# A change to a kernel

A Trainium2 kernel in raw Bass. Each change is traced through the code before it is run; then its result is given, and at the end why.

## The inputs

From the reference program:

~~~python
kernel_name = 'mk_macaron_d1_jaxref_r4_fb0402'
_drawn_inputs = setup_inputs
def setup_inputs(seed: int=0):
    np.random.seed(seed)
    _w = jnp.asarray
    def _L0_attn_setup():
        import jax, jax.numpy as jnp
        import numpy as np
        DIM_EMB = 256
        NUM_HEADS = 16
        DIM_HEAD = DIM_EMB // NUM_HEADS
        key = jax.random.key(seed)
        k1, k2, k3 = jax.random.split(key, 3)
        x = jax.random.normal(k1, (4, 512, DIM_EMB), dtype=jnp.float32)
        w_qkv = jax.random.normal(k2, (3 * NUM_HEADS * DIM_HEAD, DIM_EMB), dtype=jnp.float32) * DIM_EMB ** (-0.5)
        w_out = jax.random.normal(k3, (DIM_EMB, NUM_HEADS * DIM_HEAD), dtype=jnp.float32) * (NUM_HEADS * DIM_HEAD) ** (-0.5)
        return {'x': x, 'w_qkv': w_qkv, 'w_out': w_out}
    _L0_attn_in = _L0_attn_setup()
    def _L0_ffn_setup():
        import jax, jax.numpy as jnp
        import numpy as np
        BLOCK = 16
        _GRID = jnp.array([0.0, 0.5, 1.0, 1.5, 2.0, 3.0, 4.0, 6.0], dtype=jnp.float32)
        _MID = jnp.array([0.25, 0.75, 1.25, 1.75, 2.5, 3.5, 5.0], dtype=jnp.float32)
        def fp4_quant_dequant(x):
            shape = x.shape
            xb = x.reshape(shape[:-1] + (shape[-1] // BLOCK, BLOCK))
            scale = jnp.max(jnp.abs(xb), axis=-1, keepdims=True) / 6.0
            scale = jnp.maximum(scale, jnp.float32(1e-12))
            xn = xb / scale
            idx = jnp.searchsorted(_MID, jnp.abs(xn))
            q = _GRID[idx] * jnp.sign(xn) * scale
            return q.reshape(shape)
        def fp4_linear(x, w):
            xq = fp4_quant_dequant(x)
            wq = fp4_quant_dequant(w)
            return jnp.einsum('bsk,nk->bsn', xq, wq)
        key = jax.random.key(seed)
        k1, k2, k3, k4 = jax.random.split(key, 4)
        H, I = (256, 704)
        x = jax.random.normal(k1, (4, 1024, H), dtype=jnp.float32)
        w_gate = jax.random.normal(k2, (I, H), dtype=jnp.float32) * 0.02
        w_up = jax.random.normal(k3, (I, H), dtype=jnp.float32) * 0.02
        w_down = jax.random.normal(k4, (H, I), dtype=jnp.float32) * 0.02
        return {'x': x, 'w_gate': w_gate, 'w_up': w_up, 'w_down': w_down}
    _L0_ffn_in = _L0_ffn_setup()
    _d = {'L0_attn_x': _L0_attn_in['x'], 'L0_attn_w_qkv': _L0_attn_in['w_qkv'], 'L0_attn_w_out': _L0_attn_in['w_out'], 'L0_ffn_w_gate': _L0_ffn_in['w_gate'], 'L0_ffn_w_up': _L0_ffn_in['w_up'], 'L0_ffn_w_down': _L0_ffn_in['w_down']}
    _x0 = _d['L0_attn_x']
    _d['L0_attn_x'] = jax.random.normal(jax.random.fold_in(jax.random.key(seed), 1), (4, 2048, 256), dtype=_x0.dtype)
    del _x0
    return _d
def setup_inputs(seed=0):
    import zlib
    import numpy as np
    out = dict(_drawn_inputs(seed))
    spreads = {}
    factors = {}
    for name, (base, spread) in spreads.items():
        noise = np.random.default_rng([zlib.crc32(name.encode()), seed]).standard_normal(out[name].shape)
        drawn = base * np.exp(spread * noise) if base else spread * noise
        out[name] = jnp.asarray(drawn.astype(out[name].dtype))
    for name, factor in factors.items():
        out[name] = (out[name] * factor).astype(out[name].dtype)
    return out
~~~

## The kernel

This version passes the check below. Parts that the changes do not touch are left out, as marked.

~~~python
from contextlib import ExitStack
import numpy as np
import concourse.bass as bass
from concourse import mybir
ALU = mybir.AluOpType
ACT = mybir.ActivationFunctionType
AX = mybir.AxisListType
F32 = mybir.dt.float32
BF16 = mybir.dt.bfloat16
I32 = mybir.dt.int32
P = 128
D = 256
I = 704
H = 16
DH = 16
B, S = 4, 2048
KT = S // P
NT = B * KT
KD = D // P
FC = 6
BLK = 16
HW = I // 2
LAST = I - (FC - 1) * P
# ... lines 24 to 28 left out
def blocks_of(ap):
    return ap.rearrange("p (b k) -> p b k", k=BLK)
def spread(scale, width):
    return scale.unsqueeze(2).broadcast_to([P, width // BLK, BLK])
# ... lines 33 to 42 left out
def batches(eng, body):
    body(0)
    with eng.Fori(1, B) as b:
        body(b)
PAIRS = 6 * DH
ROWS = PAIRS + 3
LOADS = 6
def load_head(sp, m, Q, K, n, loaded):
    for s, dst, order in ((0, Q, ((0, 3, True), (1, 2, True), (2, 1, True))),
                          (1, K, ((0, 3, False), (0, 2, False), (0, 1, False)))):
        row = 0
        src = m.qk_parts[s].rearrange("a (g d) t -> a g d t", d=DH)
        for part, times, same in order:
            if same:
                ap = src[part:part + 1, n].broadcast_to([times, DH, S])
            else:
                ap = src[part:part + times, n]
            sp.dma_start(dst[row:row + times * DH, :], ap).then_inc(loaded, 16)
            row += times * DH
class Memory:
    pass
def weights_phase(nc, m, x, w_qkv, w_out, w_gate, w_up, w_down):
    GU = 2 * I // P
    W1, W2 = GU * D, KD * I
    with ExitStack() as ctx:
        def sb(name, shape, dt=F32):
            return ctx.enter_context(nc.sbuf_tensor(name, shape, dt))
        def sem(name):
            return ctx.enter_context(nc.semaphore(name))
        raw = sb("w_raw", [P, W1 + W2])
        gu, dn = raw[:, 0:W1], raw[:, W1:W1 + W2]
        gu3 = gu.rearrange("p (r d) -> p r d", d=D)
        dn3 = dn.rearrange("p (r i) -> p r i", i=I)
        qkv_raw = sb("qkv_raw", [P, 6, D])
        out_raw = sb("out_raw", [P, KD, D])
        scaled = m.va[:, 0:W1 + W2]
        rounder = m.va[:, W1 + W2:2 * (W1 + W2)]
        NB = (W1 + W2) // BLK
        amax, scale, inv = (sb(n, [P, NB]) for n in ("w_amax", "w_scale", "w_inv"))
        ps = ctx.enter_context(nc.psum_tensor("w_ps", [P, 8, 512], F32))
        gate_loaded, ffn_loaded, proj_loaded = sem("gate_w_loaded"), sem("ffn_w_loaded"), sem("proj_w_loaded")
        half = I - (I // P) * P
        full = I // P
        x_loaded = [sem(f"x_loaded{b}") for b in range(B)]
        ident_zero, ident_ready = sem("ident_zero"), sem("ident_ready")
        dve_step = sem("w_dve_step")
        ROUNDERS = 8
        gu_quantised, dn_step = sem("gate_up_quantised"), sem("w_down_step")
        DN_STEPS = 3
        turned, kept = sem("w_turned"), sem("w_kept")
        jobs = []
        for k in range(KD):
            for r in range(0, 6, 4):
                n = min(4, 6 - r)
                jobs.append(([qkv_raw[:, r + j, k * P:(k + 1) * P] for j in range(n)],
                             m.w_qkvT[:, k, r * P:(r + n) * P], P))
            jobs.append(([out_raw[:, j, k * P:(k + 1) * P] for j in range(KD)], m.w_outT[:, k, :], P))
        first_quantised = len(jobs)
        for k in range(KD):
            for r in range(0, GU, 4):
                n = min(4, GU - r)
                jobs.append(([gu3[:, r + j, k * P:(k + 1) * P] for j in range(n)],
                             m.w_guT[:, k, r * P:(r + n) * P], P))
        first_down = len(jobs)
        for c in range(FC):
            rows = P if c < FC - 1 else LAST
            jobs.append(([dn3[:, j, c * P:c * P + rows] for j in range(KD)], m.w_dnT[0:rows, c, :], rows))
        with nc.Block() as block:
            @block.sync
            def _(sp):
                sp.dma_start(gu3[:, 0:full, :], w_gate[0:full * P, :].rearrange("(r p) d -> p r d", p=P)).then_inc(gate_loaded, 16)
                sp.dma_start(gu3[0:half, full, :], w_gate[full * P:I, :]).then_inc(ffn_loaded, 16)
                sp.dma_start(gu3[half:P, full, :], w_up[0:half, :]).then_inc(ffn_loaded, 16)
                sp.dma_start(gu3[:, full + 1:GU, :], w_up[half:I, :].rearrange("(r p) d -> p r d", p=P)).then_inc(ffn_loaded, 16)
                sp.dma_start(dn3, w_down.rearrange("(r p) i -> p r i", p=P)).then_inc(ffn_loaded, 16)
                sp.dma_start(qkv_raw[:], w_qkv.rearrange("(r p) d -> p r d", p=P)).then_inc(proj_loaded, 16)
                sp.dma_start(out_raw[:], w_out.rearrange("(r p) d -> p r d", p=P)).then_inc(proj_loaded, 16)
                for b in range(B):
                    sp.dma_start(m.x[:, b * KT:(b + 1) * KT, :], x[b].rearrange("(p k) d -> p k d", k=KT)).then_inc(x_loaded[b], 16)
            @block.gpsimd
            def _(pool):
                nc.gpsimd.memset(m.ident[:], 0.0).then_inc(ident_zero, 1)
                nc.gpsimd.memset(m.ident_bf[:], 0.0).then_inc(ident_zero, 1)
                pool.wait_ge(ident_zero, 2)
                for t in (m.ident, m.ident_bf):
                    nc.gpsimd.affine_select(out=t[:], in_=t[:], compare_op=ALU.not_equal, fill=1.0, base=0,
                                            pattern=[[-1, P]], channel_multiplier=1).then_inc(ident_ready, 1)
                s_dn, r_dn = scaled[:, W1:], rounder[:, W1:]
                pool.wait_ge(dve_step, ROUNDERS)
                nc.gpsimd.tensor_tensor(s_dn, s_dn, r_dn, ALU.add).then_inc(dn_step, 1)
                pool.wait_ge(dn_step, 1)
                nc.gpsimd.tensor_tensor(s_dn, s_dn, r_dn, ALU.subtract).then_inc(dn_step, 1)
                pool.wait_ge(dn_step, 2)
                nc.gpsimd.tensor_tensor(blocks_of(dn), blocks_of(s_dn), spread(scale[:, W1 // BLK:], W2), ALU.mult).then_inc(dn_step, 1)
            @block.tensor
            def _(pe):
                pe.wait_ge(ident_ready, 2)
                pe.wait_ge(proj_loaded, 32)
                for j, (pieces, _, rows) in enumerate(jobs):
                    if j == first_quantised:
                        pe.wait_ge(gu_quantised, 1)
                    if j == first_down:
                        pe.wait_ge(dn_step, DN_STEPS)
                    if j >= 8:
                        pe.wait_ge(kept, j - 7)
                    for k, piece in enumerate(pieces):
                        last = nc.tensor.transpose(ps[0:rows, j % 8, k * P:(k + 1) * P], piece, m.ident[:])
                    last.then_inc(turned, 1)
            @block.scalar
            def _(act):
                for j, (pieces, to, rows) in enumerate(jobs):
                    act.wait_ge(turned, j + 1)
                    nc.scalar.copy(to, ps[0:rows, j % 8, 0:len(pieces) * P]).then_inc(kept, 1)
            @block.vector
            def _(dve):
                n = [0]
                def link(ins):
                    n[0] += 1
                    ins.then_inc(dve_step, 1)
# ... lines 162 to 167 stand in the diff
                dve.wait_ge(ffn_loaded, 64)
                link(nc.vector.tensor_reduce(amax[:, W0 // BLK:], blocks_of(raw[:, W0:]), AX.X, ALU.max, apply_absolute_value=True))
                nc.vector.tensor_scalar(scale[:], amax[:], 1.0 / 6.0, TINY, ALU.mult, ALU.max).then_inc(dve_step, 1)
                n[0] += 1
                link(nc.vector.tensor_scalar(inv[:], amax[:], SHRINK / 6.0, TINY, ALU.mult, ALU.max))
                link(nc.vector.reciprocal(inv[:], inv[:]))
                link(nc.vector.tensor_tensor(blocks_of(scaled), blocks_of(raw[:]), spread(inv[:], W), ALU.mult))
                link(nc.vector.tensor_scalar(rounder.bitcast(I32), scaled.bitcast(I32), EXPONENT, None, ALU.bitwise_and))
                link(nc.vector.tensor_scalar(rounder, rounder, 1.0, ROUNDER, ALU.max, ALU.mult))
                link(nc.vector.tensor_tensor(scaled[:, 0:W1], scaled[:, 0:W1], rounder[:, 0:W1], ALU.add))
                link(nc.vector.tensor_tensor(scaled[:, 0:W1], scaled[:, 0:W1], rounder[:, 0:W1], ALU.subtract))
                nc.vector.tensor_tensor(blocks_of(gu), blocks_of(scaled[:, 0:W1]), spread(scale[:, 0:W1 // BLK], W1), ALU.mult).then_inc(gu_quantised, 1)
                for b in range(B):
                    dve.wait_ge(x_loaded[b], 16)
                    for t in range(b * KT, (b + 1) * KT):
                        nc.vector.bn_stats(m.stats[:, t, :], m.x[:, t, :])
def norm_phase(nc, m, tag):
    with ExitStack() as ctx:
        def sb(name):
            return ctx.enter_context(nc.sbuf_tensor(f"{name}_{tag}", [P, NT], F32))
        mean, diff, var, root, corr = (sb(n) for n in ("mean", "diff", "var", "root", "corr"))
        dve_step = ctx.enter_context(nc.semaphore(f"norm_step_{tag}"))
        rooted = ctx.enter_context(nc.semaphore(f"rooted_{tag}"))
        VAR_STEPS = 7
        mean_e, m2_e, mean_o, m2_o = (m.stats[:, :, k] for k in (1, 2, 4, 5))
        with nc.Block() as block:
            @block.vector
            def _(dve):
                n = [0]
                def link(ins):
                    n[0] += 1
                    ins.then_inc(dve_step, 1)
                    dve.wait_ge(dve_step, n[0])
                link(nc.vector.tensor_tensor(mean[:], mean_e, mean_o, ALU.add))
                link(nc.vector.tensor_scalar(mean[:], mean[:], -0.5, None, ALU.mult))
                link(nc.vector.tensor_tensor(diff[:], mean_e, mean_o, ALU.subtract))
                link(nc.vector.tensor_tensor(diff[:], diff[:], diff[:], ALU.mult))
                link(nc.vector.tensor_tensor(var[:], m2_e, m2_o, ALU.add))
                link(nc.vector.scalar_tensor_tensor(out=var[:], in0=diff[:], scalar=D / 4.0, in1=var[:], op0=ALU.mult, op1=ALU.add))
                link(nc.vector.tensor_scalar(var[:], var[:], 1.0 / D, EPS, ALU.mult, ALU.add))
                dve.wait_ge(rooted, 1)
                link(nc.vector.reciprocal(m.rstd[:], root[:]))
                link(nc.vector.tensor_tensor(corr[:], var[:], m.rstd[:], ALU.mult))
                link(nc.vector.tensor_tensor(corr[:], corr[:], m.rstd[:], ALU.mult))
                link(nc.vector.tensor_scalar(corr[:], corr[:], -0.5, 1.5, ALU.mult, ALU.add))
                link(nc.vector.tensor_tensor(m.rstd[:], m.rstd[:], corr[:], ALU.mult))
                link(nc.vector.tensor_tensor(m.shift[:], mean[:], m.rstd[:], ALU.mult))
            @block.scalar
            def _(act):
                act.wait_ge(dve_step, VAR_STEPS)
                nc.scalar.activation(root[:], var[:], ACT.Sqrt).then_inc(rooted, 1)
def ffn_phase(nc, m, tag, out):
    with ExitStack() as ctx:
        def sb(name, shape, dt=F32):
            return ctx.enter_context(nc.sbuf_tensor(f"{name}_{tag}", shape, dt))
        def sem(name):
            return ctx.enter_context(nc.semaphore(f"{name}_{tag}"))
        def bank(name, shape):
            return ctx.enter_context(nc.psum_tensor(f"{name}_{tag}", shape, F32))
        XB, HB = D // BLK, I // BLK
        z, zs, zq = (sb(n, [P, 2, D]) for n in ("z", "z_scaled", "z_quant"))
        zM, zr = (sb(n, [P, D]) for n in ("z_rounder", "z_rounded"))
        zamax = sb("z_amax", [P, XB])
        zscale, zinv = (sb(n, [P, 2, XB]) for n in ("z_scale", "z_inv"))
# ... lines 232 to 238 stand in the diff
        ps_gu = bank("ps_gu", [P, 4, 512])
        ps_zT = bank("ps_zT", [P, 512])
        ps_hT = bank("ps_hT", [P, 1024])
        ps_dn = bank("ps_dn", [P, 512])
        z_ready, z_step, z_scaled = sem("z_ready"), sem("z_step"), sem("z_scaled_ready")
        m_step, pool_z = sem("m_step"), sem("pool_z_step")
        zT_turned, zT_kept = sem("zT_turned"), sem("zT_kept")
# ... lines 246 to 252 stand in the diff
        H_STEPS = 8
        gate = ps_gu[:, 0:2, 0:HW]
        up = ps_gu[:, 2:4, 0:HW]
        def halves(ap):
            return ap.rearrange("p (a i) -> p a i", a=2)
        with nc.Block() as block:
            @block.scalar
            def _(act):
                def step(i, q, live):
                    if live(1):
                        act.wait_ge(zT_turned, i + 2)
                        if live(-1):
                            act.wait_ge(gu_done, i)
                        nc.scalar.copy(zT[:, 1 - q, :], ps_zT[:, 0:KD * P]).then_inc(zT_kept, 1)
                    if live(-2):
# ... lines 268 to 275 stand in the diff
                        nc.scalar.activation(z[:, q, :], m.x[:, i + 4, :], ACT.Identity,
                                             bias=m.shift[:, bass.ds(i + 4, 1)], scale=m.rstd[:, bass.ds(i + 4, 1)]).then_inc(z_ready, 1)
                    if live(0):
                        act.wait_ge(gu_done, i + 1)
                        if live(-1):
                            act.wait_ge(h_step, (i - 1) * H_STEPS + 1)
                        nc.scalar.activation(halves(silu[:]), gate, ACT.Silu, scale=1.0 / SHRINK).then_inc(silu_done, 1)
                staged(act, step, NT, 4, 4)
            @block.vector
            def _(dve):
                def step(i, q, live):
                    here, z3, old = live(0), live(3), live(-3)
                    def link(k):
                        dve.wait_ge(h_step, i * H_STEPS + k)
                    if z3:
                        dve.wait_ge(z_ready, i + 4)
                        nc.vector.tensor_reduce(zamax[:], blocks_of(z[:, 1 - q, :]), AX.X, ALU.max, apply_absolute_value=True).then_inc(z_step, 1)
                    if old:
                        dve.wait_ge(dn_done, i - 2)
                        nc.vector.scalar_tensor_tensor(out=m.x[:, i - 3, :], in0=ps_dn[:, 0:D], scalar=0.5 / SHRINK**2,
                                                       in1=m.x[:, i - 3, :], op0=ALU.mult, op1=ALU.add).then_inc(x_done, 1)
                    if z3:
                        dve.wait_ge(z_step, (i + 3) * Z_STEPS + 1)
                        if live(1):
                            dve.wait_ge(pool_z, (i + 2) * PZ_STEPS)
                        nc.vector.tensor_scalar(zscale[:, 1 - q, :], zamax[:], SHRINK / 6.0, TINY, ALU.mult, ALU.max).then_inc(z_step, 1)
                    if z3:
                        dve.wait_ge(z_step, (i + 3) * Z_STEPS + 2)
                        nc.vector.reciprocal(zinv[:, 1 - q, :], zscale[:, 1 - q, :]).then_inc(z_step, 1)
                    if here:
                        dve.wait_ge(silu_done, i + 1)
                        nc.vector.tensor_tensor(halves(h[:]), up, halves(silu[:]), ALU.mult).then_inc(h_step, 1)
                    if old and out is None:
                        dve.wait_ge(x_done, i - 2)
                        nc.vector.bn_stats(m.stats[:, i - 3, :], m.x[:, i - 3, :])
                    if here:
                        link(1)
                        nc.vector.tensor_reduce(hamax[:], blocks_of(h[:]), AX.X, ALU.max, apply_absolute_value=True).then_inc(h_step, 1)
                    if here:
                        link(2)
                        if live(-2):
                            dve.wait_ge(hq_ready, i - 1)
                        nc.vector.tensor_scalar(hscale[:, q, :], hamax[:], SHRINK / 6.0, TINY, ALU.mult, ALU.max).then_inc(h_step, 1)
                    if here:
                        link(3)
                        nc.vector.reciprocal(hinv[:], hscale[:, q, :]).then_inc(h_step, 1)
                    if here:
                        link(4)
                        nc.vector.tensor_tensor(blocks_of(hs[:, q, :]), blocks_of(h[:]), spread(hinv[:], I), ALU.mult).then_inc(h_step, 1)
                    if z3:
                        dve.wait_ge(z_scaled, i + 4)
                        if live(2):
                            dve.wait_ge(pool_z, (i + 2) * PZ_STEPS + 2)
                        nc.vector.tensor_scalar(zM[:].bitcast(I32), zs[:, 1 - q, :].bitcast(I32), EXPONENT, None, ALU.bitwise_and).then_inc(m_step, 1)
                    if here:
                        link(5)
                        nc.vector.tensor_scalar(hM[:, q, :].bitcast(I32), hs[:, q, :].bitcast(I32), EXPONENT, None, ALU.bitwise_and).then_inc(h_step, 1)
                    if z3:
                        dve.wait_ge(m_step, (i + 3) * M_STEPS + 1)
                        nc.vector.tensor_scalar(zM[:], zM[:], 1.0, ROUNDER, ALU.max, ALU.mult).then_inc(m_step, 1)
                    if here:
                        link(6)
                        nc.vector.tensor_scalar(hM[:, q, :], hM[:, q, :], 1.0, ROUNDER, ALU.max, ALU.mult).then_inc(h_step, 1)
                    if here:
                        link(7)
                        nc.vector.tensor_tensor(hs[:, q, :], hs[:, q, :], hM[:, q, :], ALU.add).then_inc(h_step, 1)
                staged(dve, step, NT, 4, 4)
            @block.gpsimd
            def _(pool):
                def step(i, q, live):
                    if live(3):
                        pool.wait_ge(z_step, (i + 4) * Z_STEPS)
                        nc.gpsimd.tensor_tensor(blocks_of(zs[:, 1 - q, :]), blocks_of(z[:, 1 - q, :]), spread(zinv[:, 1 - q, :], D), ALU.mult).then_inc(z_scaled, 1)
                        pool.wait_ge(m_step, (i + 4) * M_STEPS)
                        nc.gpsimd.tensor_tensor(zr[:], zs[:, 1 - q, :], zM[:], ALU.add).then_inc(pool_z, 1)
                        pool.wait_ge(pool_z, (i + 3) * PZ_STEPS + 1)
                        nc.gpsimd.tensor_tensor(zr[:], zr[:], zM[:], ALU.subtract).then_inc(pool_z, 1)
                        pool.wait_ge(pool_z, (i + 3) * PZ_STEPS + 2)
                        if live(1):
                            pool.wait_ge(zT_turned, i + 2)
                        nc.gpsimd.tensor_tensor(blocks_of(zq[:, 1 - q, :]), blocks_of(zr[:]), spread(zscale[:, 1 - q, :], D), ALU.mult).then_inc(pool_z, 1)
                    if live(0):
                        pool.wait_ge(h_step, (i + 1) * H_STEPS)
                        if live(-1):
                            pool.wait_ge(hq_ready, i)
                        nc.gpsimd.tensor_tensor(hr[:], hs[:, q, :], hM[:, q, :], ALU.subtract).then_inc(hr_ready, 1)
# ... lines 362 to 368 stand in the diff
                def turn_z(i, q, live):
                    pe.wait_ge(pool_z, (i + 2) * PZ_STEPS)
                    if live(0):
                        pe.wait_ge(zT_kept, i + 1)
                    for k in range(KD):
                        last = nc.tensor.transpose(ps_zT[:, k * P:(k + 1) * P], zq[:, 1 - q, k * P:(k + 1) * P], m.ident[:])
                    last.then_inc(zT_turned, 1)
                def step(i, q, live):
                    first = isinstance(i, int) and i == 0
                    if live(1) and not first:
                        turn_z(i, q, live)
                    if live(-2):
                        pe.wait_ge(hq_ready, i - 1)
# ... lines 382 to 389 stand in the diff
                        if live(-1):
                            pe.wait_ge(h_step, (i - 1) * H_STEPS + 1)
                        for k in range(KD):
                            for c in range(4):
                                last = nc.tensor.matmul(ps_gu[:, c, 0:HW], zT[:, q, k * P:(k + 1) * P],
                                                        m.w_guT[:, k, c * HW:(c + 1) * HW], start=(k == 0), stop=(k == KD - 1))
                        last.then_inc(gu_done, 1)
                    if first:
                        turn_z(i, q, live)
                    if live(-2):
                        pe.wait_ge(hT_kept, i - 1)
# ... lines 401 to 410 stand in the diff
                def _(sp):
                    G = 4
                    result = out.rearrange("b (p k) d -> b p k d", k=KT)
                    with sp.Fori(0, B) as b:
                        for j in range(KT // G):
                            sp.wait_ge(x_done, b * KT + (j + 1) * G)
                            sp.dma_start(result[b, :, j * G:(j + 1) * G, :],
                                         m.x[:, bass.ds(b * KT + j * G, G), :]).then_inc(stored, 16)
                    sp.wait_ge(stored, 16 * NT // G)
def project_phase(nc, m):
    C = 4
    NC = NT // C
    W = C * P
    MAX_FROM = NC // 2
    DUOS = 2 * KT // (NC - MAX_FROM)
    with ExitStack() as ctx:
        def sb(name, shape, dt=F32):
            return ctx.enter_context(nc.sbuf_tensor(name, shape, dt))
        def sem(name):
            return ctx.enter_context(nc.semaphore(name))
        y = sb("y", [P, C, D])
        yT = sb("yT", [P, 2, KD, W])
        parts = sb("qk_parts", [P, 2, 3, 4, W], BF16)
        rest = sb("qk_rest", [P, 4, W])
        ps_T = ctx.enter_context(nc.psum_tensor("ps_yT", [P, KD, W], F32))
        ps_qk = ctx.enter_context(nc.psum_tensor("ps_qk", [P, 4, W], F32))
        ps_v = ctx.enter_context(nc.psum_tensor("ps_v", [P, C, D], F32))
        y_ready, y_turned, yT_kept = sem("y_ready"), sem("y_turned"), sem("yT_kept")
        qk_done, v_done, v_kept = sem("qk_done"), sem("v_done"), sem("v_kept")
        high, rested, middle, low = sem("high_part"), sem("rest_ready"), sem("middle_part"), sem("low_part")
        parts_stored = [sem("parts_stored0"), sem("parts_stored1")]
        STORES = 6
        duo_full, duo_used = sem("duo_full"), sem("duo_used")
        def chunks(eng, step):
            for i in range(-2, C):
                step(i, i % 2, lambda k, i=i: 0 <= i + k < NC, False)
            for lo, hi, maxima in ((C, MAX_FROM, False), (MAX_FROM, NC - 2, True)):
                with eng.Fori(lo, hi - 1, 2) as i:
                    for u in range(2):
                        step(i + u, u, lambda k: True, maxima)
            for i in range(NC - 2, NC + 2):
                step(i, i % 2, lambda k, i=i: 0 <= i + k < NC, i < NC)
        with nc.Block() as block:
            @block.scalar
            def _(act):
                def step(i, q, live, maxima):
                    if live(1):
                        act.wait_ge(y_turned, i + 2)
                        if live(-1):
                            act.wait_ge(v_done, i)
                        nc.scalar.copy(yT[:, 1 - q], ps_T[:]).then_inc(yT_kept, 1)
                    if live(-1):
                        act.wait_ge(rested, i)
                        nc.scalar.copy(parts[:, 1 - q, 1], rest[:]).then_inc(middle, 1)
                    if live(2):
                        if live(1):
                            act.wait_ge(y_turned, i + 2)
                        for j in range(C):
                            t = (i + 2) * C + j
                            last = nc.scalar.activation(y[:, j, :], m.x[:, t, :], ACT.Identity,
                                                        bias=m.shift[:, bass.ds(t, 1)], scale=m.rstd[:, bass.ds(t, 1)])
                        last.then_inc(y_ready, 1)
                    if live(0):
                        act.wait_ge(qk_done, i + 1)
                        if live(-2):
                            act.wait_ge(parts_stored[q], (i // 2) * (16 * STORES) if isinstance(i, int) else (i - q) * (8 * STORES))
                        nc.scalar.copy(parts[:, q, 0], ps_qk[:]).then_inc(high, 1)
                chunks(act, step)
            @block.tensor
            def _(pe):
                def duo(i, r, live):
                    if r == 0 and live(1):
                        pe.wait_ge(yT_kept, i + 2)
                    if r > 0:
                        pe.wait_ge(duo_used, (i - MAX_FROM) * DUOS + r)
                    else:
                        pe.wait_ge(m.qk_loaded0, 16 * LOADS)
                    for e in range(2):
                        kb = 2 * (r % 2) + e
                        last = nc.tensor.matmul(ps_T[:, e, :], m.Q0[0:PAIRS, bass.ds((i - MAX_FROM) * (DUOS // 2 * P) + r // 2 * P, P)],
                                                m.K0[0:PAIRS, kb * W:(kb + 1) * W], start=True, stop=True)
                    last.then_inc(duo_full, 1)
                def step(i, q, live, maxima):
                    if live(1):
# ... lines 495 to 497 left out
                        for j in range(C):
                            for k in range(KD):
                                last = nc.tensor.transpose(ps_T[:, k, j * P:(j + 1) * P], y[:, j, k * P:(k + 1) * P], m.ident[:])
                        last.then_inc(y_turned, 1)
                    if live(0):
# ... lines 503 to 505 left out
                        for f in range(4):
                            for k in range(KD):
                                last = nc.tensor.matmul(ps_qk[:, f, :], m.w_qkvT[:, k, f * P:(f + 1) * P], yT[:, q, k, :],
                                                        start=(k == 0), stop=(k == KD - 1))
                            if f == 3:
                                last.then_inc(qk_done, 1)
# ... lines 512 to 515 left out
                        for j in range(C):
                            for k in range(KD):
                                last = nc.tensor.matmul(ps_v[:, j, :], yT[:, q, k, j * P:(j + 1) * P], m.w_qkvT[:, k, 2 * D:3 * D],
                                                        start=(k == 0), stop=(k == KD - 1))
                        last.then_inc(v_done, 1)
# ... lines 521 to 524 left out
            def _(dve):
                v_at = m.va.rearrange("p (b h k d) -> p b k h d", b=B, h=H, d=DH)
                def body(b, maxima):
                    for cc in range(NC // B):
# ... lines 529 to 539 left out
                        for j in range(C):
                            last = nc.vector.tensor_copy(v_at[:, b, cc * C + j], ps_v[:, j].rearrange("p (h d) -> p h d", d=DH))
                        last.then_inc(v_kept, 1)
# ... lines 543 to 553 left out
            def _(sp):
                def store(b):
                    for cc in range(NC // B):
                        sp.wait_ge(low, b * (NC // B) + cc + 1)
                        for s in range(2):
                            for part in range(3):
                                rows = m.qk_parts[s, part].rearrange("(b f p) t -> b p f t", b=B, p=P)
                                sp.dma_start(rows[b, :, :, cc * W:(cc + 1) * W],
# ... lines 562 to 570 left out
def attend_phase(nc, m):
# ... lines 572 to 582 left out
    with ExitStack() as ctx:
        def sb(name, shape, dt=F32):
            return ctx.enter_context(nc.sbuf_tensor(name, shape, dt))
        def sem(name):
            return ctx.enter_context(nc.semaphore(name))
        Q = [m.Q0] + [sb(f"Q{s}", [ROWS, S], BF16) for s in range(1, SLOTS)]
        K = [m.K0] + [sb(f"K{s}", [ROWS, S], BF16) for s in range(1, SLOTS)]
        V = [sb(f"V{s}", [P, KT, 32]) for s in range(SLOTS)]
        probs = sb("probs", [P, 4, HALF])
        OT = sb("OT", [P, 512])
# ... lines 593 to 598 left out
        ps_s = ctx.enter_context(nc.psum_tensor("ps_s", [P, 2, HALF], F32))
        ps_o = ctx.enter_context(nc.psum_tensor("ps_o", [P, 512], F32))
        ps_b = ctx.enter_context(nc.psum_tensor("ps_b", [P, RING, 512], F32))
        qk_loaded = [m.qk_loaded0] + [sem(f"qk_loaded{s}") for s in range(1, SLOTS)]
        v_ready, ones_set = sem("v_ready"), sem("ones_set")
        bank_full, bank_free = sem("bank_full"), sem("bank_free")
        neg_ready, neg_step, neg_loaded = sem("neg_ready"), sem("neg_step"), sem("neg_loaded")
        scored, exped, pv_done = sem("scored"), sem("exped"), sem("pv_done")
        o_kept, inv_done, rows_set = sem("o_kept"), sem("inv_done"), sem("rows_of_ones_set")
# ... lines 608 to 640 left out
        with nc.Block() as block:
# ... lines 642 to 693 left out
            def _(act):
                def keep_o(g):
# ... lines 696 to 698 left out
                    nc.scalar.copy(OT[:], ps_o[:]).then_inc(o_kept, 1)
# ... lines 700 to 711 left out
            def _(dve):
# ... lines 713 to 726 left out
                def normalise(ring, g):
# ... lines 728 to 734 left out
                    nc.vector.tensor_tensor(to[:, g - 1], o[:, :, :, 0:DH],
                                            denom[:].unsqueeze(3).broadcast_to([P, 4, 4, DH]), ALU.mult).then_inc(bank_free, 1)
# ... lines 737 to 761 left out
            def _(pe):
# ... lines 763 to 780 left out
                def turn_o(ring, g):
                    pe.wait_ge(o_kept, g)
                    bank = take(ring)
                    for j in range(4):
                        last = nc.tensor.transpose(ps_b[:, bank, j * P:(j + 1) * P], OT[:, j * P:(j + 1) * P], m.ident[:])
                    last.then_inc(bank_full, 1)
                def values(g, s, kt):
# ... lines 788 to 792 left out
                    for c in range(4):
                        last = nc.tensor.matmul(ps_o[32 * c:32 * c + 32, :], V[s][:, kt, :],
                                                probs[:, (2 * kt + c // 2) % 4, (c % 2) * 512:(c % 2 + 1) * 512],
                                                start=(kt == 0), stop=(kt == KT - 1))
                    last.then_inc(pv_done, 1)
                def body(g, s):
# ... lines 799 to 801 left out
                    for kt in range(KT):
                        for maxima, c in ORDER:
# ... lines 804 to 813 left out
                            last = nc.tensor.matmul(ps_s[:, half, (c % 2) * 512:(c % 2 + 1) * 512], K[s][:, kt * P:(kt + 1) * P],
                                                    Q[s][:, c * 512:(c + 1) * 512], start=True, stop=True)
                            if c % 2:
                                last.then_inc(scored, 1)
# ... lines 818 to 834 left out
def merge_phase(nc, m):
    G = 4
    NG = NT // G
    with ExitStack() as ctx:
        def sb(name, shape, dt=F32):
            return ctx.enter_context(nc.sbuf_tensor(name, shape, dt))
        def sem(name):
            return ctx.enter_context(nc.semaphore(name))
        a = sb("a", [P, 2, G, H, DH])
        aT = sb("aT", [P, 2, G * KD, P])
        ps_T = ctx.enter_context(nc.psum_tensor("ps_aT", [P, 2, G * KD, P], F32))
        ps_y = ctx.enter_context(nc.psum_tensor("ps_y", [P, 2, G, D], F32))
        a_ready, a_turned, aT_kept = sem("a_ready"), sem("a_turned"), sem("aT_kept")
        y_done, x_done = sem("y_done"), sem("x2_done")
        with nc.Block() as block:
            @block.gpsimd
            def _(pool):
                heads = m.va.rearrange("p (b h k d) -> p b k h d", b=B, h=H, d=DH)
                def body(b):
                    for j in range(NG // B):
# ... lines 855 to 857 left out
                        for t in range(G):
                            last = nc.gpsimd.tensor_copy(a[:, j % 2, t], heads[:, b, j * G + t])
                        last.then_inc(a_ready, 1)
                batches(pool, body)
            @block.tensor
            def _(pe):
                def step(i, q, live):
                    if live(1):
# ... lines 866 to 868 left out
                        for t in range(G):
                            flat = a[:, 1 - q, t].rearrange("p h d -> p (h d)")
                            for k in range(KD):
                                last = nc.tensor.transpose(ps_T[:, 1 - q, t * KD + k, :], flat[:, k * P:(k + 1) * P], m.ident[:])
                        last.then_inc(a_turned, 1)
                    if live(0):
# ... lines 875 to 877 left out
                        for t in range(G):
                            for k in range(KD):
                                last = nc.tensor.matmul(ps_y[:, q, t, :], aT[:, q, t * KD + k, :], m.w_outT[:, k, :],
                                                        start=(k == 0), stop=(k == KD - 1))
                        last.then_inc(y_done, 1)
                staged(pe, step, NG, 2, 1)
            @block.scalar
            def _(act):
                def step(i, q, live):
                    if live(0):
# ... lines 888 to 890 left out
                        nc.scalar.copy(aT[:, q], ps_T[:, q]).then_inc(aT_kept, 1)
# ... lines 892 to 903 left out
def program(nc, x, w_qkv, w_out, w_gate, w_up, w_down, out, qk_parts):
    with ExitStack() as ctx:
        def sb(name, shape, dt=F32):
            return ctx.enter_context(nc.sbuf_tensor(name, shape, dt))
        m = Memory()
        m.x = sb("x_res", [P, NT, D])
        m.va = sb("v_then_heads", [P, NT * D])[:]
        m.w_guT = sb("w_guT", [P, KD, 2 * I])
        m.w_dnT = sb("w_dnT", [P, FC, D])
        m.w_qkvT = sb("w_qkvT", [P, KD, 3 * D])
        m.w_outT = sb("w_outT", [P, KD, D])
        m.ident = sb("ident", [P, P])
# ... lines 916 to 924 left out
        with ExitStack() as heads_only:
            m.Q0, m.K0 = (heads_only.enter_context(nc.sbuf_tensor(n, [ROWS, S], BF16)) for n in ("Q0", "K0"))
# ... lines 927 to 933 left out
def kernel(**inputs):
# ... lines 935 to 942 left out
    out = nc.dram_tensor("out", (B, S, D), F32, kind="ExternalOutput").ap()
    qk_parts = nc.dram_tensor("qk_parts_dram", (2, 3, B * H * DH, S), BF16, kind="Internal").ap()
# ... lines 945 to 947 left out
~~~

## The check

Each version is built for the chip and then run in the instruction-level simulator with its race detector on. The run must end, and the outputs must be finite and agree with the reference within bounds. A version can fail by a data race, a semaphore race, a deadlock, NaN or inf, wrong values, a read of memory that it has not written, or a refusal by the build. The simulator fills memory that was never written with NaN and refuses most reads of bytes that still belong to an earlier tile.

## Change 1, to the kernel above

~~~diff
--- before.py
+++ after.py
@@ -162,6 +162,7 @@
                     dve.wait_ge(dve_step, n[0])
                 W = W1 + W2
                 W0 = full * D
+                nc.vector.memset(m.w_dnT[LAST:P, FC - 1, :], 0.0)
                 dve.wait_ge(gate_loaded, 16)
                 nc.vector.tensor_reduce(amax[:, 0:W0 // BLK], blocks_of(raw[:, 0:W0]), AX.X, ALU.max, apply_absolute_value=True).then_inc(dve_step, 1)
                 n[0] += 1
@@ -232,7 +233,8 @@
         zT = sb("zT", [P, 2, KD * P])
         silu = sb("silu", [P, I])
         h, hr = (sb(n, [P, I]) for n in ("h", "h_rounded"))
-        hs, hM, hq = (sb(n, [P, 2, I]) for n in ("h_scaled", "h_rounder", "h_quant"))
+        hs, hM = (sb(n, [P, 2, I]) for n in ("h_scaled", "h_rounder"))
+        hq = sb("h_quant", [P, 2, FC * P])
         hamax, hinv = (sb(n, [P, HB]) for n in ("h_amax", "h_inv"))
         hscale = sb("h_scale", [P, 2, HB])
         hT = sb("hT", [P, 2, FC * P])
@@ -246,7 +248,7 @@
         gu_done, silu_done, h_step, hr_ready, hq_ready = (sem(n) for n in ("gu_done", "silu_done", "h_step", "hr_ready", "hq_ready"))
         hT_turned, hT_kept, dn_done, x_done = sem("hT_turned"), sem("hT_kept"), sem("dn_done"), sem("x_done")
         stats_done = sem("stats_done")
-        stored = sem("stored")
+        stored, pad_set = sem("stored"), sem("pad_set")
         Z_STEPS = 3
         M_STEPS = 2
         PZ_STEPS = 3
@@ -268,8 +270,7 @@
                         act.wait_ge(hT_turned, i - 1)
                         if live(-4):
                             act.wait_ge(dn_done, i - 3)
-                        nc.scalar.copy(hT[:, q, 0:(FC - 1) * P], ps_hT[:, 0:(FC - 1) * P])
-                        nc.scalar.copy(hT[0:LAST, q, (FC - 1) * P:], ps_hT[0:LAST, (FC - 1) * P:FC * P]).then_inc(hT_kept, 1)
+                        nc.scalar.copy(hT[:, q, :], ps_hT[:, 0:FC * P]).then_inc(hT_kept, 1)
                     if live(4):
                         if live(2):
                             act.wait_ge(z_scaled, i + 3)
@@ -362,7 +363,8 @@
                         pool.wait_ge(hr_ready, i + 1)
                         if live(-2):
                             pool.wait_ge(hT_turned, i - 1)
-                        nc.gpsimd.tensor_tensor(blocks_of(hq[:, q, :]), blocks_of(hr[:]), spread(hscale[:, q, :], I), ALU.mult).then_inc(hq_ready, 1)
+                        nc.gpsimd.tensor_tensor(blocks_of(hq[:, q, 0:I]), blocks_of(hr[:]), spread(hscale[:, q, :], I), ALU.mult).then_inc(hq_ready, 1)
+                nc.gpsimd.memset(hq[:, :, I:], 0.0).then_inc(pad_set, 1)
                 staged(pool, step, NT, 4, 4)
             @block.tensor
             def _(pe):
@@ -382,8 +384,7 @@
                         if live(-3):
                             pe.wait_ge(hT_kept, i - 2)
                         for c in range(FC):
-                            rows = P if c < FC - 1 else LAST
-                            last = nc.tensor.transpose(ps_hT[0:rows, c * P:(c + 1) * P], hq[:, q, c * P:c * P + rows], m.ident[:])
+                            last = nc.tensor.transpose(ps_hT[:, c * P:(c + 1) * P], hq[:, q, c * P:(c + 1) * P], m.ident[:])
                         last.then_inc(hT_turned, 1)
                     if live(0):
                         pe.wait_ge(zT_kept, i + 1)
@@ -401,10 +402,10 @@
                         if live(-3):
                             pe.wait_ge(x_done, i - 2)
                         for c in range(FC):
-                            rows = P if c < FC - 1 else LAST
-                            last = nc.tensor.matmul(ps_dn[:, 0:D], hT[0:rows, q, c * P:(c + 1) * P], m.w_dnT[0:rows, c, :],
+                            last = nc.tensor.matmul(ps_dn[:, 0:D], hT[:, q, c * P:(c + 1) * P], m.w_dnT[:, c, :],
                                                     start=(c == 0), stop=(c == FC - 1))
                         last.then_inc(dn_done, 1)
+                pe.wait_ge(pad_set, 1)
                 staged(pe, step, NT, 4, 4)
             if out is not None:
                 @block.sync
~~~

### Trace

1. Hunks in diff order.
 - Weights phase, DVE: a new `memset(m.w_dnT[LAST:P, FC - 1, :], 0.0)` ahead of the `gate_loaded` wait, with no increment.
 - FFN allocations: `hq` grows from `[P, 2, 704]` to `[P, 2, 768]`; `hs` and `hM` keep their shape.
 - FFN semaphores: `pad_set` is added.
 - ACT: two copies out of `ps_hT` become one of columns 0:768 on all partitions, carrying `hT_kept`.
 - Pool: the `hq` multiply is narrowed to `0:I`; one memset of `hq[:, :, I:]` increments `pad_set` before `staged`.
 - PE: six full 128x128 transposes, six K=128 matmuls, and one `wait_ge(pad_set, 1)` before `staged`.

2. Numbers: `LAST = 704 - 5*128 = 64`, `FC*P = 768`, so the pad is 64 columns per slot. Chunk 5 covers `hq` columns 640:768, of which 640:704 are data and 704:768 pad. After the transpose, data is on partitions 0:64 of `ps_hT[:, 640:768]` and pad on 64:128.

3. DVE memset. Its target is partitions 64:128 of `w_dnT` row 5, 256 fp32 elements, in SBUF. It starts at partition 64 and has no input operand, so no pair of inputs can start in different quadrants. Is the same area written by anything else? The job for c=5 is `m.w_dnT[0:rows, c, :]` with `rows = LAST = 64`, so ACT's copy writes partitions 0:64 only; jobs c=0..4 write other rows. The two writers are disjoint in bytes. `w_dnT` is allocated by `program` and outlives all phases, and no other printed line writes it.

4. Does the memset disturb `dve_step`? It increments nothing, so `n[0]` and Pool's `wait_ge(dve_step, ROUNDERS)` keep their counts: two reduces, scale, inv, reciprocal, multiply, mask and rounder make 8. The rounder is the eighth, as before.

5. What orders this memset before PE's read in the FFN phase? The memset has no increment of its own, but the read is in another `nc.Block()`. The same boundary must carry `bn_stats(m.stats...)`, which has no increment and whose results the norm block reads with no wait. It also carries the last ACT copies into `w_guT` and `w_dnT`, whose final `kept` values PE never waits for (its last wait is `kept >= j - 7`). The block boundary is therefore a completion point across engines in this program, and the memset is the first of a long DVE stream before it. The order holds.

6. Space. `hq` grows by 2*64*4 = 512 bytes per partition. The printed persistent buffers and the FFN ones come to roughly 198 KiB, against about 208 KiB usable per the Trainium skill's SBUF page. Lines 916 to 924 are left out, but the small buffers they must name (`ident_bf`, `stats`, `rstd`, `shift`) are about 2 KiB and already in that figure. The growth is small against the gap.

7. Pool memset placement. It sits at the indentation of `staged`, after the body of `step`, so it is issued once and `pad_set` reaches 1 once. `pad_set` comes from `sem(n)`, which adds the tag, so each FFN call has its own. The pattern `hq[:, :, I:]` is elements 704:768 and 1472:1536 of each partition. The multiplies write 0:704 for q=0 and 768:1472 for q=1. Could a Pool write run into the pad of a slot? The ranges do not meet, so unsynchronised Pool cores give no hazard between them. GpSimd writes SBUF here, which is legal.

8. Narrowed multiply: `blocks_of(hq[:, q, 0:I])` is 44 blocks of 16, matching `hr` (704 columns) and `spread(hscale[:, q, :], I)` with 44 scales. Without the slice it would have been 48 blocks; the slice is there. The slot stride changes to 768, and every printed user of `hq` except the pad memset, which takes both slots, indexes by `q`, so each finds the right slot.

9. PE transposes, first trip. PE passes `pad_set >= 1`; Pool's memset has no wait in front, so there is no cycle. At i=2, q=0 PE waits `hq_ready >= 1` and reads `hq[:, 0, 0:768]`: 0:704 by Pool's multiply of tile 0, 704:768 by the memset. Both are ordered through waited semaphores. A middle trip i=31, q=1 reads tile 29 after `hq_ready >= 30`; tile 31 reuses that slot on Pool after `hT_turned >= 30`, which is tile 29's transpose. The last trip i=65, q=1 waits `hq_ready >= 64`. The pad is never rewritten, so one wait suffices for all trips.

10. PSUM. `ps_hT` is 1024 columns, two banks; chunks 0..3 land in the first, 4 and 5 in the second, so no chunk crosses a bank. Chunk 5 now also writes partitions 64:128. Is that area free? Before tile i-2 is transposed, PE waits `hT_kept >= i - 2`, which is tile i-3's copy. That copy is the single one reading all 768 columns on all partitions, and the increment rides on it. At i=3: `hT_kept >= 1`, tile 0 evacuated. The transposes overwrite rather than accumulate, so earlier bits in the bank do not enter.

11. ACT copy. It waits `hT_turned >= i - 1` (tile i-2), and `dn_done >= i - 3` once live(-4) holds. At i=4, q=0 it overwrites `hT[:, 0]` used by tile 0, after `dn_done >= 1`. At i=66 and beyond live(-2) is false, as the last tile is copied at i=65. Count per tile stays one `hT_kept`. Source and destination are both `[128, 768]`. The source crossing the bank edge at column 512 is not new in kind (0:640 crossed it too), and the PSUM page of the Trainium skill limits only a matmul output to one bank. The removed copy had no wait of its own.

12. Down matmuls. For all six c: stationary `hT[:, q, c*128:(c+1)*128]` is [128,128], moving `m.w_dnT[:, c, :]` is [128,256], output `ps_dn[:, 0:256]` in one bank. The wait `hT_kept >= i - 1` covers tile i-2 in slot q, the same slot ACT wrote. For c=5 the added K rows are `hT` partitions 64:128, zeros transposed through a written identity, times `w_dnT` partitions 64:128, zeros. Could NaN enter through 0 times unwritten memory? Both memsets close it. The sum gains exact zeros. `start` at c=0 and `stop` at c=5 remain.

13. Second FFN call: `hq` may occupy bytes of other phases, but its memset runs again in the new block and its own `pad_set` is awaited. `w_dnT`'s zero rows persist from the weights phase, with no later printed writer.

14. Weighing. Nothing found changes a count, leaves a byte unwritten or opens an unordered access. The riskiest new access is PE's read of `m.w_dnT[64:128, 5, :]`, written by a memset without an increment; it is closed by the end of the weights `nc.Block()`, on which `m.stats` depends in the same way. Next is the `hq` pad, closed by `pe.wait_ge(pad_set, 1)`. The forecast is a pass with unchanged values.

Verdict before the run: it passes the check (chance of passing: 93 in 100).

### Result

The version passed the check. It also gave the right result on a Trainium2 chip.

## Why change 1 passed

A near version failed with a data race:

~~~text
RaceCondition: Serialization hazard (Pool instruction with Q7 core 4 writing SBUF partitions 64-79 then Pool instruction with Q7 core 0 writing SBUF partitions 64-79): the earlier instruction is Pool instruction #6 and engine Pool is only synchronized with Pool instructions through #4 when the current instruction issues; two Q7 cores both reading, or both writing, the same 16 SBUF partitions at the same time can corrupt data and hang the Pool engine (seen on trn2 hardware). Make the Pool engine wait for the earlier instruction's completion before it issues the current one.
Earlier instruction:
[cut]
~~~

From that version to this one:

~~~diff
--- before.py
+++ after.py
@@ -124,5 +124,4 @@
                 nc.gpsimd.memset(m.ident[:], 0.0).then_inc(ident_zero, 1)
                 nc.gpsimd.memset(m.ident_bf[:], 0.0).then_inc(ident_zero, 1)
-                nc.gpsimd.memset(m.w_dnT[LAST:P, FC - 1, :], 0.0)
                 pool.wait_ge(ident_zero, 2)
                 for t in (m.ident, m.ident_bf):
@@ -164,4 +163,5 @@
                 W = W1 + W2
                 W0 = full * D
+                nc.vector.memset(m.w_dnT[LAST:P, FC - 1, :], 0.0)
                 dve.wait_ge(gate_loaded, 16)
                 nc.vector.tensor_reduce(amax[:, 0:W0 // BLK], blocks_of(raw[:, 0:W0]), AX.X, ALU.max, apply_absolute_value=True).then_inc(dve_step, 1)
~~~

The zero rows of `m.w_dnT` are where this could most easily have broken. The down matmul for c=5 now contracts all 128 partitions, so partitions 64:128 need a writer, and the engine matters. Here `nc.vector.memset(m.w_dnT[LAST:P, FC - 1, :], 0.0)` does it on DVE, ahead of the weights block's end and of every FFN read.

The near version put that memset on Pool directly after the memset of `m.ident_bf`, with no wait between. The settled rule, consistent with the message, counts Q7 cores from the operand's start partition. In a start-0 memset partitions 64-79 belong to core 4; in one starting at `LAST` = 64 they belong to core 0. The message reports that order, core 4 then core 0, both writing 64-79, with Pool synchronised only through #4 while the earlier write is #6. The cut text does not name the pair; it is likely `m.ident_bf` then `m.w_dnT`. The tensors differ, but the stated hazard concerns partitions, not bytes.

With the memset on DVE, every printed Pool compute operand in this block starts at partition 0, as does the new `nc.gpsimd.memset(hq[:, :, I:], 0.0)`, so each core keeps its own 16 partitions. `pe.wait_ge(pad_set, 1)` orders that pad before PE reads it. The version passed in the simulator and gave the right result on the chip.

The trace in hindsight. The forecast was right. Steps 3, 5 and 12 decide it: disjoint writers, a block end before the read, and zeros on both sides of the added K rows.

Step 7 is false where it says "The ranges do not meet, so unsynchronised Pool cores give no hazard between them". Disjoint bytes do not clear two cores on the same 16 partitions. What clears it is that the pad memset and the multiplies all start at partition 0, giving the same core map. The same reasoning would have passed the near version.

Step 6 rested partly on left-out lines 916 to 924. The pass settles that the space fits and that the unincremented DVE memset is ordered before the FFN reads.

To carry over. When a change adds a Pool compute instruction on a partition slice that does not start at 0, check which Q7 core serves each 16 partitions in it and in the Pool instructions not yet waited for, even if the tensors are different.
